# A change to a kernel

A Trainium2 kernel in raw Bass. Each change is traced through the code before it is run; then its result is given, and at the end why.

## The inputs

From the reference program:

~~~python
kernel_name = 'mk_lm_tower_d2_tok_ids4096_r4_d88e54'
~~~

The reference program's inputs, by name, type and shape:

~~~text
x: int32 [2, 1024]
L0_tok_W: float32 [1024, 4100]
L0_tok_b: float32 [1024]
L0_attn_w_down: float32 [128, 1024]
L0_attn_b_down: float32 [128]
L0_attn_w_up: float32 [1024, 128]
L0_attn_b_up: float32 [1024]
L0_attn_gate1: float32 []
L0_attn_hy_in_w: float32 [552, 128]
L0_attn_hy_conv_w: float32 [288, 1, 7]
L0_attn_hy_conv_b: float32 [288]
L0_attn_hy_dt_bias: float32 [4]
L0_attn_hy_A_log: float32 [4]
L0_attn_hy_D: float32 [4]
L0_attn_hy_fcD_w: float32 [4, 256]
L0_attn_hy_norm_w: float32 [256]
L0_attn_hy_out_w: float32 [128, 256]
L0_ffn_base_W: float32 [1024, 1024]
L0_ffn_router_W: float32 [8, 1024]
L0_ffn_lora_A: float32 [8, 1024, 16]
L0_ffn_lora_B: float32 [8, 16, 1024]
L1_attn_W_in: float32 [4096, 1024]
L1_attn_conv_w: float32 [2048, 4]
L1_attn_conv_b: float32 [2048]
L1_attn_Wx: float32 [96, 2048]
L1_attn_dt_ln_w: float32 [64]
L1_attn_b_ln_w: float32 [16]
L1_attn_c_ln_w: float32 [16]
L1_attn_Wdt: float32 [2048, 64]
L1_attn_dt_bias: float32 [2048]
L1_attn_A: float32 [2048, 16]
L1_attn_D_param: float32 [2048]
L1_attn_W_out: float32 [1024, 2048]
L1_ffn_ternary: int8 [1024, 1024]
L1_ffn_scales: float32 [8192]
~~~

## The kernel

This version passes the check below. Parts that the changes do not touch are left out, as marked.

~~~python
import concourse.bass as bass
from concourse import mybir
from contextlib import ExitStack
P = 128
FP = mybir.dt.float32
I32 = mybir.dt.int32
U32 = mybir.dt.uint32
ALU = mybir.AluOpType
ACT = mybir.ActivationFunctionType
HID = 1024
TOK = 2048
ROW = 1024
KT = HID // P
BANK = 512
LN_EPS = 1e-5
ORDER = 4
VOC1 = HID + 1
DIN = 256
DST = 16
TAP_NOW, TAP_BEFORE = 6, 5
EXPERTS, RANK = 8, 16
ER = EXPERTS * RANK
LORA_SCALE = 2.0
CHUNKS = 4
HALF = 256
LN_EXP = "natural_log_exp_and_others"
C_ROW0 = 32
class Steps:
    def __init__(self, engine, sem):
        self.engine, self.sem, self.at, self.reg = engine, sem, 0, None
    def value(self):
        return self.at if self.reg is None else self.reg + self.at
    def link(self, instruction):
        self.mark(instruction)
        self.wait()
    def mark(self, instruction):
        instruction.then_inc(self.sem, 1)
        self.at += 1
    def wait(self):
        self.engine.wait_ge(self.sem, self.value())
def apart(engine, sem):
    engine.sem_inc(sem, 1)
def identity(nc, pool, tile, sem):
    nc.gpsimd.memset(tile, 0.0).then_inc(sem, 1)
    pool.wait_ge(sem, 1)
    nc.gpsimd.affine_select(out=tile, in_=tile, compare_op=ALU.not_equal, fill=1.0, base=0,
                            pattern=[[-1, P]], channel_multiplier=1).then_inc(sem, 1)
def layer0(nc, a, h_dram):
    with ExitStack() as ctx:
        def sb(name, shape, dt=FP):
            return ctx.enter_context(nc.sbuf_tensor(name, shape, dt))
        def sem(name):
            return ctx.enter_context(nc.semaphore(name))
# ... lines 54 to 79 left out
        H = sb("l0_H", [P, 2, 4, HID])
        X = sb("l0_X", [P, 2, HID])
# ... lines 82 to 95 left out
        BC = Bs
        sp = sb("l0_sp", [P, 2, BANK])
# ... lines 98 to 110 left out
        ps = ctx.enter_context(nc.psum_tensor("l0_ps", [P, 8, BANK], FP))
# ... lines 112 to 153 left out
        s_up = sem("l0_up")
# ... lines 155 to 166 left out
        def group(q, last):
            return q // 2, q % 2, (4 + q) % 8 if q < 4 or last else (5, 0)[q % 2]
        def rows(c, tt):
            return h_dram[bass.ds(c * HALF + ((tt // 2) * ROW + (tt % 2) * P), P), :]
# ... lines 171 to 211 left out
            def gather(c, tt):
                pool.wait_ge(s_emb_free, c * 4 + (tt + 1))
                nc.gpsimd.tensor_copy(idx_now[:, tt, :], idx[:, c * 2 + 8 * (tt // 2) + tt % 2, :]).then_inc(s_now, 1)
                pool.wait_ge(s_now, c * 4 + (tt + 1))
                for k in range(ORDER):
                    nc.gpsimd.indirect_dma_start(
                        out=emb[:, tt % 2, k, :], out_offset=None, in_=a["tok_W"],
                        in_offset=bass.IndirectOffsetOnAxis(ap=idx_now[:, tt, k:k + 1], axis=0))\
                        .then_inc(s_emb[tt % 2], 16)
            def up_base(c, tt):
                h = H[:, c % 2, tt, :]
                if c == 0 and tt == 0:
                    pool.wait_ge(s_w, 16 * 11)
                pool.wait_ge(s_x, c * 8 + (tt + 1))
                nc.gpsimd.tensor_tensor(h, h, X[:, tt % 2, :], ALU.add).then_inc(s_hx, 1)
                pool.wait_ge(s_hx, c * 4 + (tt + 1))
                nc.gpsimd.tensor_tensor(h, h, up_b[:], ALU.add).then_inc(s_hb, 1)
# ... lines 229 to 241 left out
            def transposes(tt, base):
                pe.wait_ge(s_x, base + tt + 1)
                for h in range(2):
                    for q in range(4):
                        k = 4 * h + q
                        ins = nc.tensor.transpose(ps[:, 2 * tt + h, P * q:P * q + P],
                                                  X[:, tt % 2, P * k:P * k + P], ident[:])
                    ins.then_inc(s_xt, 1)
            def product(out, parts):
                for n, (lhsT, rhs) in enumerate(parts):
                    ins = nc.tensor.matmul(out, lhsT, rhs, start=(n == 0), stop=(n == len(parts) - 1))
                return ins
            def mixture(q, last=False):
                tt, h, bank = group(q, last)
                product(ps[:, bank, :], [(xTb[:, k, P * tt:P * tt + P], w_base[:, k, BANK * h:BANK * h + BANK])
                                         for k in range(KT)]
                        + [(midT[:, tt, :], w_lora_b[:, BANK * h:BANK * h + BANK])]).then_inc(s_base, 1)
# ... lines 259 to 343 left out
            def inverse_std(tt, base):
                act.wait_ge(s_var, base + tt + 1)
                step.link(nc.scalar.activation(lnv[:, tt:tt + 1], mv[:, tt, 1:2], ACT.Ln, bias=eps[:]))
                nc.scalar.activation(rstd[:, tt:tt + 1], lnv[:, tt:tt + 1], ACT.Exp, scale=-0.5).then_inc(s_rstd, 1)
            def transposed(tt, base, xT):
                for h in range(2):
                    act.wait_ge(s_xt, base + (2 * tt + h + 1))
                    nc.scalar.activation(xT[:, 4 * h:4 * h + 4, P * tt:P * tt + P],
                                         ps[:, 2 * tt + h, :].rearrange("p (k t) -> p k t", t=P), ACT.Copy)\
                        .then_inc(s_xT, 1)
            def embedded(c):
                inverse_std(0, c * 8)
                for tt in range(1, 4):
                    inverse_std(tt, c * 8)
                    transposed(tt - 1, c * 16, xTa)
                transposed(3, c * 16, xTa)
# ... lines 360 to 423 left out
            def mean_var(tt, src):
                for h in range(2):
                    ins = nc.vector.bn_stats(stats[:, tt, h, :], src[:, tt, BANK * h:BANK * h + BANK])
                step.link(ins)
                apart(dve, s_apart_dve)
                nc.vector.bn_aggr(mv[:, tt, :], stats[:, tt, :, :]).then_inc(s_var, 1)
            def normalise(tt, base, src):
                if base + tt >= 2:
                    dve.wait_ge(s_xt, 2 * (base + tt - 1))
                dve.wait_ge(s_rstd, base + tt + 1)
                ts_(X[:, tt % 2, :], src[:, tt, :], mv[:, tt, 0:1], rstd[:, tt:tt + 1], ALU.subtract, ALU.mult)\
                    .then_inc(s_x, 1)
# ... lines 436 to 448 left out
            def mixed(c, q):
                tt, h, bank = group(q, c == CHUNKS - 1)
                half = H[:, c % 2, tt, BANK * h:BANK * h + BANK]
                dve.wait_ge(s_base, c * 8 + q + 1)
                tt_(half, ps[:, bank, :], half, ALU.add).then_inc(s_h2, 1)
# ... lines 454 to 540 left out
FR = mybir.dt.float32r
DI = 2048
DT = DI // P
NS = 16
DT_RANK = 64
B_ROW, C_ROW, SSM = 64, 96, 112
TAPS = 4
RMS_EPS = 1e-6
UNITS = TOK // BANK
COLS = TAPS + 3 + NS
CONV_B, DT_B, D_P, A_0 = TAPS, TAPS + 1, TAPS + 2, TAPS + 3
HB, DL, YB, UB, GB = 0, 4, 5, 6, 7
SX = 6
OUT_ORDER = (2, 3, 0, 1)
OVER_H = 24
REP = 5
FOLDED = (0, 2, 4)
CONV_AT = (0, 2, 5, 6)
DELTA_AT = (3, 4)
PROJECT_AT = (0, 4, 8, 10, 12, 14, 16, 16, 16)
ORDER_Y = (1, 0, 3, 2, 5, 4, 6, 7)
def layer1(nc, a, h_dram, y_dram, out):
    with ExitStack() as ctx:
        def sb(name, shape, dt=FP):
            return ctx.enter_context(nc.sbuf_tensor(name, shape, dt))
        def sem(name):
            return ctx.enter_context(nc.semaphore("l1_" + name))
# ... lines 568 to 577 left out
        halo = sb("l1_halo", [P, DT, TAPS - 1])
# ... lines 579 to 585 left out
        s3 = sb("l1_s3", [P, 4, BANK])
        spl = sb("l1_spl", [P, BANK])
        up = sb("l1_up", [P, TAPS - 1 + BANK])
        acc = sb("l1_acc", [P, 2, BANK])
        stats = sb("l1_stats", [P, 8, 2, 6])
        mv = sb("l1_mv", [P, 8, 2])
        lnv = sb("l1_lnv", [P, 8])
        rstd = sb("l1_rstd", [P, 8])
        ps = ctx.enter_context(nc.psum_tensor("l1_ps", [P, 8, BANK], FP))
        slab_at = -(-nc.sbuf_base // 32) * 32
        slab = sb("l1_slab", [P, 20 * HID + 16])
        def at(name, offset, shape, dt=FP, base=slab_at):
            return nc.alloc_sbuf_tensor_at("l1_" + name, shape, dt, offset=base + offset)
        KB = 1024
        rep = at("rep", 0, [P, 2 * NS, BANK])
        dBu = at("dBu", 64 * KB, [P, 2, 4, BANK])
        H = at("H", 48 * KB, [P, 4, HID])
# ... lines 603 to 605 left out
        wh = at("wh", 0, [P, 2, HID], FR)
        wl = at("wl", 8 * KB, [P, 2, HID], FR)
# ... lines 608 to 620 left out
        delta, du = s3[:, 0:2, :], s3[:, 2:4, :]
        def column(j, n):
            return cols[:, bass.ds(j, 1), n:n + 1].rearrange("p a n -> p (a n)")
        def tile(t, j):
            return t[:, bass.ds(j, 1), :].rearrange("p a n -> p (a n)")
        def slice3(t, j):
            return t[bass.ds(j, 1), :, :].rearrange("a p n -> p (a n)")
        s_const = sem("const")
        s_w = sem("weights")
# ... lines 630 to 644 left out
        s_up = sem("up_in")
        s_edge = sem("edge")
        s_conv = sem("conv")
        s_u = sem("u_s")
        s_sg = sem("sg_s")
# ... lines 650 to 662 left out
        s_spl = sem("spl_s")
        s_delta = sem("delta")
# ... lines 665 to 670 left out
        s_sum = sem("sum")
        s_yt = sem("yt")
        s_y = sem("y")
        s_ys = sem("ys")
        s_fin = [sem(f"fin{n}") for n in range(2)]
        s_hi = sem("hi")
        s_lo = sem("lo")
        s_po = sem("po")
# ... lines 679 to 689 left out
        def rows(dram, K, t):
            return dram[K * BANK + t * P:K * BANK + (t + 1) * P, :]
        def norms_before(K):
            return 4 * (min(K + 2, UNITS) + K)
        def tiles(engine, body, first, last):
            for j in range(first):
                body(j, j % 2, j, False)
            with engine.Fori(0, (last - first) // 2) as jj:
                for par in range(2):
                    body(jj * 2 + (first + par), (first + par) % 2, first, False)
            for j in range(last, DT):
                body(j, j % 2, first, j == DT - 1)
        @block.sync
        def _(sp):
            for dst, name in ((cols, "cols"), (ln_w, "ln_w")):
                sp.dma_start(dst[:], a[name]).then_inc(s_w, 16)
            def norm_loads(K, before, tiles_=range(4)):
                for t in tiles_:
                    if t >= 2:
                        sp.wait_ge(s_xt, 2 * (before + t - 1))
                    sp.dma_start(Hn[:, t % 2, :], rows(h_dram, K, t)).then_inc(s_hn[t % 2], 16)
            def w_u(K, i):
                sp.dma_start(ring[:, 0, :], slice3(a["w_in"], i)).then_inc(s_winu, 16)
            def w_g(K, i):
                sp.dma_start(ring[:, 1, :], slice3(a["w_in"], i + DT)).then_inc(s_wing, 16)
# ... lines 715 to 725 left out
            for K in range(UNITS):
# ... lines 727 to 734 left out
                def tile_transfers(j, par, early, last, K=K, more=more):
                    m = K * DT + j
                    if early >= 1:
                        sp.wait_ge(s_y, m)
                        sp.dma_start(slice3(y_dram, m - 1), tile(u, j - 1)).then_inc(s_ys, 16)
                    if last is not True and not (isinstance(j, int) and j >= DT - 2):
                        sp.wait_ge(s_dl, m + 2)
                        sp.dma_start(w_dt[:], slice3(a["w_dt"], j + 2)).then_inc(s_wdt, 16)
                    if more and early >= 1:
                        sp.wait_ge(s_pu, m + DT)
                        w_u(K + 1, j)
                        sp.wait_ge(s_pg, m + DT)
                        w_g(K + 1, j)
                tiles(sp, tile_transfers, 4, 14)
                sp.wait_ge(s_y, K * DT + DT)
                sp.dma_start(slice3(y_dram, K * DT + DT - 1), tile(u, DT - 1)).then_inc(s_ys, 16)
                for j in range(DT):
                    sp.wait_ge(s_ys, 16 * (K * DT + j + 1))
                    if j >= 2:
                        sp.wait_ge(s_lo, K * DT + j - 1)
                    sp.dma_start(yr[:, j % 2, :], y_dram[K * DT + j, :, :]).then_inc(s_fin[j % 2], 16)
                    sp.dma_start(wr[:, j % 4, :], a["w_out"][j, :, :]).then_inc(s_fin[j % 2], 16)
                    if j % 4 == 1:
                        t = j // 4
                        sp.dma_start(H[:, t, :], rows(h_dram, K, t)).then_inc(s_hl, 16)
                def tern_loads(k, K=K):
                    if k >= 2:
                        sp.wait_ge(s_wf, K * KT + k - 1)
                    sp.dma_start(tern[:, k % 2, :].bitcast(I32), a["tern"][k, :, :]).then_inc(s_tern[k % 2], 16)
                    sp.dma_start(srow[:, k % 2, :], a["scales"][k, :].partition_broadcast(P)).then_inc(s_tern[k % 2], 16)
# ... lines 765 to 795 left out
                def gated(j, K=K):
                    pool.wait_ge(s_yt, K * DT + j + 2)
                    nc.gpsimd.tensor_tensor(tile(u, j), tile(u, j), tile(sg, j), ALU.mult).then_inc(s_y, 1)
                def fold(j, n, K=K):
                    p = FOLDED[n]
                    pool.wait_ge(s_g, (K * DT + j) * 8 + (p + 3))
                    nc.gpsimd.tensor_tensor(g[:, p % 4, 0, :], g[:, p % 4, 0, :], g[:, p % 4, 1, :], ALU.add)\
                        .then_inc(s_gs, 1)
# ... lines 804 to 822 left out
        def _(pe):
            pe.sem_inc(s_sum, 8)
            pe.wait_ge(s_const, 11)
            def transposes(t, src, x_done):
                pe.wait_ge(s_x, x_done)
                for h in range(2):
                    for q in range(4):
                        k = 4 * h + q
                        ins = nc.tensor.transpose(ps[:, 2 * t + h, P * q:P * q + P],
                                                  src[:, t % 2, P * k:P * k + P], ident[:])
                    ins.then_inc(s_xt, 1)
            def product(out_, parts):
                for n, (lhsT, rhs) in enumerate(parts):
                    ins = nc.tensor.matmul(out_, lhsT, rhs, start=(n == 0), stop=(n == len(parts) - 1))
                return ins
            def project_step(K, i, s):
                m = K * DT + i
                slot, bank, k = (0, UB, s) if s < KT else (1, GB, s - KT)
                if s == 0:
                    pe.wait_ge(s_winu, m * 16 + 16)
                    pe.wait_ge(s_up, m + 1)
                if s == KT:
                    pe.wait_ge(s_wing, m * 16 + 16)
                    pe.wait_ge(s_sg, m + 1)
                ins = nc.tensor.matmul(ps[:, bank, :], ring[:, slot, P * k:P * k + P], xT[:, k, :],
                                       start=(k == 0), stop=(k == KT - 1))
                if k == KT - 1:
                    ins.then_inc((s_pu, s_pg)[slot], 1)
            def dt_product(K, j):
                m = K * DT + j
                pe.wait_ge(s_wdt, m * 16 + 16)
                if not (K == 0 and isinstance(j, int) and j == 0):
                    pe.wait_ge(s_delta, m)
                product(ps[:, DL, :], [(w_dt[:], ssm[0:DT_RANK, :])]).then_inc(s_dl, 1)
# ... lines 857 to 869 left out
            def dt_b_c(K):
                w = w_x if K else w_x0
                pe.wait_ge(s_wx, K * 16 + 16)
                pe.wait_ge(s_u, K * DT + DT + 1)
                product(ps[0:SSM, SX, :], [(w[:, j, :], u[:, j, :]) for j in range(DT)]).then_inc(s_ssm, 1)
            def mean_squares(K):
                pe.wait_ge(s_sqr, K + 1)
                product(ps[0:SSM, SX + 1, :], [(block1[:], sqr[:])]).then_inc(s_ms, 1)
            dt_b_c(0)
            mean_squares(0)
            for K in range(UNITS):
# ... lines 881 to 893 left out
                def y_sums(j, par, early, last, K=K, more=more):
                    m = K * DT + j
                    for at_, p in enumerate(ORDER_Y):
# ... lines 897 to 903 left out
                        if p in FOLDED:
                            pe.wait_ge(s_gs, m * len(FOLDED) + (FOLDED.index(p) + 1))
                        else:
                            pe.wait_ge(s_g, m * 8 + (p + 3))
# ... lines 908 to 912 left out
                if more:
                    for s in range(2 * KT):
                        project_step(K + 1, DT - 1, s)
                pe.wait_ge(s_yt, K * DT + DT + 1)
                if more:
                    pe.wait_ge(s_up, (K + 2) * DT + 1)
                    pe.wait_ge(s_sg, (K + 2) * DT + 1)
                def split_products(parts, w, first, last):
                    for t in range(4):
                        xh_, xl_ = parts(t)
                        for n, (l, r) in enumerate(((xh_, 0), (xh_, 1), (xl_, 0))):
                            for h in range(2):
                                ins = nc.tensor.matmul(ps[:, 2 * t + h, :], l, w[r][:, BANK * h:BANK * h + BANK],
                                                       start=(first and n == 0), stop=(last and n == 2))
                    return ins
                for j in range(DT):
                    pe.wait_ge(s_lo, K * DT + j + 1)
                    split_products(lambda t: (yh[:, j % 2, P * t:P * t + P], yl[:, j % 2, P * t:P * t + P]),
                                   (wh[:, j % 2, :], wl[:, j % 2, :]), j == 0, j == DT - 1).then_inc(s_po, 1)
                if more:
                    pe.wait_ge(s_h3, K * 4 + 1)
                    dt_b_c(K + 1)
# ... lines 935 to 959 left out
        def _(act):
# ... lines 961 to 967 left out
            def inverse_std(t, done):
                act.wait_ge(s_var, done)
                step.link(nc.scalar.activation(lnv[:, t:t + 1], mv[:, t, 1:2], ACT.Ln, bias=eps5[:]))
                nc.scalar.activation(rstd[:, t:t + 1], lnv[:, t:t + 1], ACT.Exp, scale=-0.5).then_inc(s_rstd, 1)
            def transposed(t, dst, done):
                for h in range(2):
                    act.wait_ge(s_xt, done + 2 * t + h + 1)
                    nc.scalar.activation(dst[:, 4 * h:4 * h + 4, P * t:P * t + P],
                                         ps[:, 2 * t + h, :].rearrange("p (k t) -> p k t", t=P), ACT.Copy)\
                        .then_inc(s_xT, 1)
            def softplus(K, j, part):
                if part == 0:
                    act.wait_ge(s_dl, K * DT + j + 1)
                    step.link(nc.scalar.activation(spl[:], ps[:, DL, :], ACT.Abs, bias=column(j, DT_B)))
                elif part == 1:
                    step.link(nc.scalar.activation(spl[:], spl[:], ACT.Exp, scale=-1.0))
                else:
                    nc.scalar.activation(spl[:], spl[:], ACT.Ln, bias=1.0).then_inc(s_spl, 1)
            def take_u(K, i):
                m = K * DT + i
                act.wait_ge(s_pu, m + 1)
                act.wait_ge(s_edge, m + 1)
                nc.scalar.activation(up[:, TAPS - 1:], ps[:, UB, :], ACT.Copy).then_inc(s_up, 1)
            def silu_gate(K, i):
                m = K * DT + i
                act.wait_ge(s_pg, m + 1)
                if K:
                    act.wait_ge(s_y, m - DT + 1)
                nc.scalar.activation(tile(sg, i), ps[:, GB, :], ACT.Silu).then_inc(s_sg, 1)
            def silu_u(K, i):
                m = K * DT + i
                act.wait_ge(s_conv, m + 1)
                if K:
                    act.wait_ge(s_ys, (m - DT + 1) * 16)
                nc.scalar.activation(tile(u, i), acc[:, 0, :], ACT.Silu, bias=column(i, CONV_B)).then_inc(s_u, 1)
            nc.scalar.preload_act_table_set(LN_EXP)
            for t in range(4):
                inverse_std(t, t + 1)
                transposed(t, xh, 0)
            def high_weights(i, slot):
                act.wait_ge((s_winu, s_wing)[slot], 16 * i + 16)
                nc.scalar.activation(wh[:, slot, :], ring[:, slot, :], ACT.Copy).then_inc(s_wh[slot], 1)
            def project_0(i, more):
                take_u(0, i)
                if more:
                    high_weights(i + 1, 0)
                silu_gate(0, i)
                if more:
                    high_weights(i + 1, 1)
                silu_u(0, i)
            high_weights(0, 0)
            high_weights(0, 1)
            nc.scalar.preload_act_table(ACT.Silu)
            with act.Fori(0, DT - 1) as i:
                project_0(i, True)
            project_0(DT - 1, False)
            nc.scalar.preload_act_table_set(LN_EXP)
            for t in range(4):
                inverse_std(t, 4 + t + 1)
                transposed(t, xT, 8)
            def inverse_rms(K):
                act.wait_ge(s_ssm, K + 1)
                nc.scalar.activation(sqr[:], ps[0:SSM, SX, :], ACT.Square).then_inc(s_sqr, 1)
                act.wait_ge(s_ms, K + 1)
                step.link(nc.scalar.activation(rr[:], ps[0:SSM, SX + 1, :], ACT.Ln, scale=rlen[:], bias=eps6[0:SSM, :]))
                nc.scalar.activation(rr[:], rr[:], ACT.Exp, scale=-0.5).then_inc(s_rr, 1)
            inverse_rms(0)
            for K in range(UNITS):
                more = K + 1 < UNITS
                act.wait_ge(s_ssmn, K + 1)
                if K:
                    act.wait_ge(s_fl, K * KT)
                nc.scalar.activation(sh[:], ssm[:], ACT.Copy).then_inc(s_sh, 1)
                for part in range(3):
                    softplus(K, 0, part)
                for n in range(0, 2 * NS, 2):
                    act.wait_ge(s_bp, K * 2 * NS + n + 1)
                    if K and n == OVER_H:
                        act.wait_ge(s_out, K * 64)
                    nc.scalar.activation(rep[:, n, :], ps[:, REP + n % 3, :], ACT.Copy).then_inc(s_repa, 1)
                def decays(j, par, early, last, K=K, more=more):
                    m = K * DT + j
                    act.wait_ge(s_delta, m + 1)
                    for n in range(NS):
                        if n % 2 == 0:
                            act.wait_ge(s_g, m * 8 + (n // 2 + 1))
                        nc.scalar.activation(ps[:, HB + n % 4, :], delta[:, par, :], ACT.Exp, scale=column(j, A_0 + n))\
                            .then_inc(s_dA, 1)
                        if n == 3 and more and early >= 2:
                            if early >= 3:
                                silu_u(K + 1, j - 3)
                            silu_gate(K + 1, j - 2)
                            nc.scalar.preload_act_table_set(LN_EXP)
                        if 4 <= n < 7 and not last:
                            softplus(K, j + 1, n - 4)
                        if n == 13 and more and early >= 1:
                            take_u(K + 1, j - 1)
                for j in range(4):
                    decays(j, j % 2, j, False)
                at_, pairs = step.at, 5
                with act.Fori(0, pairs) as jj:
                    step.reg = jj * 4
                    for par in range(2):
                        decays(jj * 2 + (4 + par), par, 4, False)
                assert step.at == at_ + 4
                step.reg, step.at = None, at_ + 4 * pairs
                decays(DT - 2, 0, 4, False)
                decays(DT - 1, 1, 4, True)
                def high(j, K=K):
                    act.wait_ge(s_fin[j % 2], K * 256 + (j // 2) * 32 + 32)
                    if j >= 2:
                        act.wait_ge(s_po, K * DT + j - 1)
                    elif K:
                        act.wait_ge(s_pf, K * KT)
                    nc.scalar.activation(yh[:, j % 2, :], yr[:, j % 2, :], ACT.Copy)
                    nc.scalar.activation(wh[:, j % 2, :], wr[:, j % 4, :], ACT.Copy).then_inc(s_hi, 1)
                if more:
                    silu_u(K + 1, DT - 3)
                    silu_gate(K + 1, DT - 2)
                    take_u(K + 1, DT - 1)
                    silu_u(K + 1, DT - 2)
                high(0)
                high(1)
                if more:
                    silu_gate(K + 1, DT - 1)
                    silu_u(K + 1, DT - 1)
                nc.scalar.preload_act_table_set(LN_EXP)
                for j in range(2, DT):
                    high(j)
# ... lines 1097 to 1120 left out
        def _(dve):
# ... lines 1122 to 1128 left out
            def mean_var(t, src):
                for h in range(2):
                    ins = nc.vector.bn_stats(stats[:, t, h, :], src[:, BANK * h:BANK * h + BANK])
                step.link(ins)
                nc.vector.bn_aggr(mv[:, t, :], stats[:, t, :, :]).then_inc(s_var, 1)
            def project_norm(K, v0, tiles_=range(4)):
                for t in tiles_:
                    dve.wait_ge(s_hn[t % 2], K * 32 + (t // 2) * 16 + 16)
                    mean_var(t, Hn[:, t % 2, :])
                    dve.wait_ge(s_rstd, v0 + t + 1)
                    ts_(Hn[:, t % 2, :], Hn[:, t % 2, :], mv[:, t, 0:1], rstd[:, t:t + 1], ALU.subtract, ALU.mult)\
                        .then_inc(s_x, 1)
            def normalise_dt_b_c(K):
                dve.wait_ge(s_sqr, K + 1)
                ts_(raw[:], ps[0:SSM, SX, :], ln_w[:], None, ALU.mult).then_inc(s_raw, 1)
                dve.wait_ge(s_raw, K + 1)
                dve.wait_ge(s_rr, K + 1)
                tt_(ssm[:], raw[:], rr[:], ALU.mult).then_inc(s_ssmn, 1)
            def edge(K, i):
                if K % 2:
                    nc.vector.tensor_copy(up[:, 0:TAPS - 1], tile(halo, i)).then_inc(s_edge, 1)
                else:
                    nc.vector.memset(up[:, 0:TAPS - 1], 0.0).then_inc(s_edge, 1)
            def conv(K, i, part, last=False):
                m = K * DT + i
                if part == 0:
                    dve.wait_ge(s_up, m + 2)
                    dve.wait_ge(s_edge, m + 1)
                    step.mark(ts_(acc[:, 1, :], up[:, 0:BANK], column(i, 0), None, ALU.mult))
                elif part < TAPS - 1:
                    step.wait()
                    step.mark(stt(acc[:, 1, :], up[:, part:part + BANK], column(i, part), acc[:, 1, :], ALU.mult, ALU.add))
                else:
                    if K % 2 == 0:
                        nc.vector.tensor_copy(tile(halo, i), up[:, BANK:BANK + TAPS - 1])
                    step.wait()
                    dve.wait_ge(s_u, m + 1)
                    stt(acc[:, 0, :], up[:, 3:3 + BANK], column(i, 3), acc[:, 1, :], ALU.mult, ALU.add).then_inc(s_conv, 1)
                    if not last:
                        edge(K, i + 1)
            def make_delta(K, j, par, part):
                m = K * DT + j
                if part == 0:
                    dve.wait_ge(s_spl, m + 1)
                    step.mark(ts_(delta[:, par, :], ps[:, DL, :], column(j, DT_B), 0.0, ALU.add, ALU.max))
                else:
                    step.wait()
                    tt_(delta[:, par, :], delta[:, par, :], spl[:], ALU.add).then_inc(s_delta, 1)
            def finish_y(K, j):
                m = K * DT + j
                dve.wait_ge(s_sum, m * 8 + 16)
                stt(tile(u, j), tile(u, j), column(j, D_P), ps[:, YB, :], ALU.mult, ALU.add).then_inc(s_yt, 1)
            def low(dst, src, high, sem_):
                tt_(dst, src, high.bitcast(FP), ALU.subtract).then_inc(sem_, 1)
            def low_ssm(K):
                dve.wait_ge(s_sh, K + 1)
                low(sl[:], ssm[:], sh[:], s_sl)
            def low_tiles(x0, ts=range(4)):
                for t in ts:
                    for h in range(2):
                        dve.wait_ge(s_xT, x0 + 2 * t + h + 1)
                        part = lambda x: x[:, 4 * h:4 * h + 4, P * t:P * t + P]
                        low(part(xl), ps[:, 2 * t + h, :].rearrange("p (k t) -> p k t", t=P), part(xh), s_xl)
            def low_weights(i, slot):
                dve.wait_ge(s_wh[slot], i + 1)
                low(wl[:, slot, :], ring[:, slot, :], wh[:, slot, :], s_wl[slot])
            project_norm(0, 0)
            low_weights(0, 0)
            low_weights(0, 1)
            low_tiles(0)
            edge(0, 0)
            at_, per = step.at, TAPS - 1
            with dve.Fori(0, DT - 1) as i:
                step.reg = i * per
                low_weights(i + 1, 0)
                for part in range(TAPS):
                    conv(0, i, part)
                low_weights(i + 1, 1)
            step.reg, step.at = None, at_ + per * (DT - 1)
            for part in range(TAPS):
                conv(0, DT - 1, part, last=True)
            project_norm(1, 4)
            normalise_dt_b_c(0)
            for K in range(UNITS):
                more = K + 1 < UNITS
                hf = K % 2
                if K == 0:
                    low_ssm(0)
                make_delta(K, 0, 0, 0)
                make_delta(K, 0, 0, 1)
                for n in range(1, 2 * NS, 2):
                    dve.wait_ge(s_bp, K * 2 * NS + n + 1)
                    if K and n == OVER_H + 1:
                        dve.wait_ge(s_out, K * 64)
                    nc.vector.tensor_copy(rep[:, n, :], ps[:, REP + n % 3, :]).then_inc(s_repd, 1)
                dve.wait_ge(s_repa, K * NS + NS)
                if more:
                    edge(K + 1, 0)
                def scan_tile(j, par, early, last, K=K, more=more, hf=hf):
                    m = K * DT + j
                    def scan(n):
                        dve.wait_ge(s_dA, m * NS + (n + 1))
                        if n % 4 == 0:
                            dve.wait_ge(s_dBu, m * 4 + (n // 4 + 1))
                        init = state[:, bass.ds(j, 1), n:n + 1].rearrange("p a n -> p (a n)") if hf else 0.0
                        nc.vector.tensor_tensor_scan(ps[:, HB + n % 4, :], ps[:, HB + n % 4, :],
                                                     dBu[:, (n // 4) % 2, n % 4, :], init, ALU.mult, ALU.add)\
                            .then_inc(s_scan, 1)
                    for p in range(8):
                        scan(2 * p)
                        scan(2 * p + 1)
                        if p == 1 and early >= 1:
                            finish_y(K, j - 1)
                        if p in CONV_AT and more and early >= 2:
                            conv(K + 1, j - 2, CONV_AT.index(p))
                        if p in DELTA_AT and not last:
                            make_delta(K, j + 1, 1 - par, DELTA_AT.index(p))
                        dve.wait_ge(s_sum, m * 8 + (ORDER_Y.index((p + 4) % 8) + 1 + (8 if p >= 4 else 0)))
                        dve.wait_ge(s_scan, m * NS + (2 * p + 2 + 8))
                        h2 = ps[:, HB + 2 * (p % 2):HB + 2 * (p % 2) + 2, :]
                        if hf == 0:
                            nc.vector.tensor_copy(state[:, bass.ds(j, 1), 2 * p:2 * p + 2],
                                                  h2[:, :, BANK - 1:BANK].rearrange("p n a -> p a n"))
                        tt_(g[:, p % 4, :, :], h2, rep[:, NS + 2 * p:NS + 2 * p + 2, :], ALU.mult).then_inc(s_g, 1)
                for j in range(4):
                    scan_tile(j, j % 2, j, False)
                at_, pairs = step.at, 5
                per = 2 * (1 + (TAPS - 1 if more else 0))
                with dve.Fori(0, pairs) as jj:
                    step.reg = jj * per
                    for par in range(2):
# ... lines 1260 to 1263 left out
                scan_tile(DT - 1, 1, 4, True)
                finish_y(K, DT - 1)
                if more:
                    for i in (DT - 2, DT - 1):
                        for part in range(TAPS):
                            conv(K + 1, i, part, last=(i == DT - 1))
                for j in range(DT):
                    if j >= 2:
                        dve.wait_ge(s_po, K * DT + j - 1)
                    dve.wait_ge(s_hi, K * DT + j + 1)
                    tt_(yl[:, j % 2, :], yr[:, j % 2, :], yh[:, j % 2, :].bitcast(FP), ALU.subtract)
                    low(wl[:, j % 2, :], wr[:, j % 4, :], wh[:, j % 2, :], s_lo)
                dve.wait_ge(s_po, K * DT + DT)
                dve.wait_ge(s_hl, K * 64 + 64)
                for t in (3, 0, 1, 2):
# ... lines 1279 to 1315 left out
def layouts(x, L0_tok_W, L0_tok_b, L0_attn_w_down, L0_attn_b_down, L0_attn_w_up, L0_attn_b_up, L0_attn_gate1,
# ... lines 1317 to 1320 left out
    P, DIN, DST, HD = 128, 256, 16, 64
    def k_tiles(w_t):
        return w_t.reshape(-1, P, w_t.shape[1]).transpose(1, 0, 2)
    def channels(v):
        return v.reshape((-1, P) + v.shape[1:]).swapaxes(0, 1)
# ... lines 1326 to 1339 left out
    def apart(v):
        return np.concatenate([v[:DST], np.zeros_like(v[:DST]), v[DST:]])
# ... lines 1342 to 1350 left out
    conv = np.concatenate([L0_attn_hy_conv_w[:, 0, :], L0_attn_hy_conv_b[:, None]], axis=1)
# ... lines 1352 to 1354 left out
def layouts1(L1_attn_W_in, L1_attn_conv_w, L1_attn_conv_b, L1_attn_Wx, L1_attn_dt_ln_w, L1_attn_b_ln_w,
# ... lines 1356 to 1358 left out
    P, DI, NS, RANK = 128, 2048, 16, 64
    f = L1_attn_W_in.dtype
    def channels(v):
        return v.reshape(-1, P, v.shape[1]).swapaxes(0, 1)
    def rows_padded(w):
        return np.concatenate([w[:RANK + NS], np.zeros((NS,) + w.shape[1:], f), w[RANK + NS:]], axis=0)
# ... lines 1365 to 1375 left out
def tower(nc, a, out):
    h_dram = nc.dram_tensor("residual", (TOK, HID), FP).ap()
    layer0(nc, a, h_dram)
    y_dram = nc.dram_tensor("gated_y", (UNITS * DT, P, BANK), FP).ap()
    layer1(nc, a, h_dram, y_dram, out)
def kernel(**inputs):
# ... lines 1382 to 1387 left out
    a = {name: nc.dram_tensor(f"in_{name}", v.shape, mybir.dt.from_np(v.dtype), kind="ExternalInput").ap()
         for name, v in arrays.items()}
    out = nc.dram_tensor("out", (TOK, HID), FP, kind="ExternalOutput").ap()
# ... lines 1391 to 1394 left out
~~~

## The check

Each version is built for the chip and then run in the instruction-level simulator with its race detector on. The run must end, and the outputs must be finite and agree with the reference within bounds. A version can fail by a data race, a semaphore race, a deadlock, NaN or inf, wrong values, a read of memory that it has not written, or a refusal by the build. The simulator fills memory that was never written with NaN and refuses most reads of bytes that still belong to an earlier tile.

## Change 1, to the kernel above

~~~diff
--- before.py
+++ after.py
@@ -555,9 +555,9 @@
 OVER_H = 24
 REP = 5
 FOLDED = (0, 2, 4)
-CONV_AT = (0, 2, 5, 6)
-DELTA_AT = (3, 4)
-PROJECT_AT = (0, 4, 8, 10, 12, 14, 16, 16, 16)
+CONV_AT = (4, 5, 6)
+DELTA_AT = 3
+PROJECT_AT = (0, 8, 8, 10, 12, 14, 16, 16, 16)
 ORDER_Y = (1, 0, 3, 2, 5, 4, 6, 7)
 def layer1(nc, a, h_dram, y_dram, out):
     with ExitStack() as ctx:
@@ -586,7 +586,6 @@
         s3 = sb("l1_s3", [P, 4, BANK])
         spl = sb("l1_spl", [P, BANK])
         up = sb("l1_up", [P, TAPS - 1 + BANK])
-        acc = sb("l1_acc", [P, 2, BANK])
         stats = sb("l1_stats", [P, 8, 2, 6])
         mv = sb("l1_mv", [P, 8, 2])
         lnv = sb("l1_lnv", [P, 8])
@@ -623,6 +622,8 @@
             return cols[:, bass.ds(j, 1), n:n + 1].rearrange("p a n -> p (a n)")
         def tile(t, j):
             return t[:, bass.ds(j, 1), :].rearrange("p a n -> p (a n)")
+        def acc_bank(K):
+            return UB if K else YB
         def slice3(t, j):
             return t[bass.ds(j, 1), :, :].rearrange("a p n -> p (a n)")
         s_const = sem("const")
@@ -840,7 +841,7 @@
                 slot, bank, k = (0, UB, s) if s < KT else (1, GB, s - KT)
                 if s == 0:
                     pe.wait_ge(s_winu, m * 16 + 16)
-                    pe.wait_ge(s_up, m + 1)
+                    pe.wait_ge(s_u, m + 1)
                 if s == KT:
                     pe.wait_ge(s_wing, m * 16 + 16)
                     pe.wait_ge(s_sg, m + 1)
@@ -913,22 +914,27 @@
                 if more:
                     for s in range(2 * KT):
                         project_step(K + 1, DT - 1, s)
-                pe.wait_ge(s_yt, K * DT + DT + 1)
-                if more:
-                    pe.wait_ge(s_up, (K + 2) * DT + 1)
-                    pe.wait_ge(s_sg, (K + 2) * DT + 1)
-                def split_products(parts, w, first, last):
+                def split_products(parts, w, first, last, free=None):
                     for t in range(4):
+                        if free:
+                            free(t)
                         xh_, xl_ = parts(t)
                         for n, (l, r) in enumerate(((xh_, 0), (xh_, 1), (xl_, 0))):
                             for h in range(2):
                                 ins = nc.tensor.matmul(ps[:, 2 * t + h, :], l, w[r][:, BANK * h:BANK * h + BANK],
                                                        start=(first and n == 0), stop=(last and n == 2))
                     return ins
+                def scan_banks_free(t, K=K, more=more):
+                    if t == YB // 2:
+                        pe.wait_ge(s_yt, K * DT + DT + 1)
+                    if t == UB // 2 and more:
+                        pe.wait_ge(s_u, (K + 2) * DT + 1)
+                        pe.wait_ge(s_sg, (K + 2) * DT + 1)
                 for j in range(DT):
                     pe.wait_ge(s_lo, K * DT + j + 1)
                     split_products(lambda t: (yh[:, j % 2, P * t:P * t + P], yl[:, j % 2, P * t:P * t + P]),
-                                   (wh[:, j % 2, :], wl[:, j % 2, :]), j == 0, j == DT - 1).then_inc(s_po, 1)
+                                   (wh[:, j % 2, :], wl[:, j % 2, :]), j == 0, j == DT - 1,
+                                   scan_banks_free if j == 0 else None).then_inc(s_po, 1)
                 if more:
                     pe.wait_ge(s_h3, K * 4 + 1)
                     dt_b_c(K + 1)
@@ -975,19 +981,28 @@
                     nc.scalar.activation(dst[:, 4 * h:4 * h + 4, P * t:P * t + P],
                                          ps[:, 2 * t + h, :].rearrange("p (k t) -> p k t", t=P), ACT.Copy)\
                         .then_inc(s_xT, 1)
-            def softplus(K, j, part):
+            def softplus(K, j, par, part):
                 if part == 0:
                     act.wait_ge(s_dl, K * DT + j + 1)
+                    step.mark(nc.scalar.activation(delta[:, par, :], ps[:, DL, :], ACT.Relu, bias=column(j, DT_B)))
+                elif part == 1:
                     step.link(nc.scalar.activation(spl[:], ps[:, DL, :], ACT.Abs, bias=column(j, DT_B)))
-                elif part == 1:
+                elif part == 2:
                     step.link(nc.scalar.activation(spl[:], spl[:], ACT.Exp, scale=-1.0))
                 else:
-                    nc.scalar.activation(spl[:], spl[:], ACT.Ln, bias=1.0).then_inc(s_spl, 1)
+                    nc.scalar.activation(ps[:, DL, :], spl[:], ACT.Ln, bias=1.0).then_inc(s_spl, 1)
             def take_u(K, i):
                 m = K * DT + i
                 act.wait_ge(s_pu, m + 1)
-                act.wait_ge(s_edge, m + 1)
-                nc.scalar.activation(up[:, TAPS - 1:], ps[:, UB, :], ACT.Copy).then_inc(s_up, 1)
+                act.wait_ge(s_conv, m)
+                act.wait_ge(s_u, m + 1)
+                step.mark(nc.scalar.activation(up[:, TAPS - 1:], ps[:, UB, :], ACT.Copy))
+                if K % 2:
+                    step.link(nc.scalar.activation(up[:, 0:TAPS - 1], tile(halo, i), ACT.Copy))
+                else:
+                    step.link(nc.scalar.activation(tile(halo, i), ps[:, UB, BANK - TAPS + 1:BANK], ACT.Copy))
+                nc.scalar.activation(ps[:, acc_bank(K), :], ps[:, UB, :], ACT.Copy, scale=column(i, TAPS - 1))\
+                    .then_inc(s_up, 1)
             def silu_gate(K, i):
                 m = K * DT + i
                 act.wait_ge(s_pg, m + 1)
@@ -999,7 +1014,7 @@
                 act.wait_ge(s_conv, m + 1)
                 if K:
                     act.wait_ge(s_ys, (m - DT + 1) * 16)
-                nc.scalar.activation(tile(u, i), acc[:, 0, :], ACT.Silu, bias=column(i, CONV_B)).then_inc(s_u, 1)
+                nc.scalar.activation(tile(u, i), ps[:, acc_bank(K), :], ACT.Silu, bias=column(i, CONV_B)).then_inc(s_u, 1)
             nc.scalar.preload_act_table_set(LN_EXP)
             for t in range(4):
                 inverse_std(t, t + 1)
@@ -1018,8 +1033,11 @@
             high_weights(0, 0)
             high_weights(0, 1)
             nc.scalar.preload_act_table(ACT.Silu)
+            at_, per = step.at, 2
             with act.Fori(0, DT - 1) as i:
+                step.reg = i * per
                 project_0(i, True)
+            step.reg, step.at = None, at_ + per * (DT - 1)
             project_0(DT - 1, False)
             nc.scalar.preload_act_table_set(LN_EXP)
             for t in range(4):
@@ -1038,8 +1056,8 @@
                 if K:
                     act.wait_ge(s_fl, K * KT)
                 nc.scalar.activation(sh[:], ssm[:], ACT.Copy).then_inc(s_sh, 1)
-                for part in range(3):
-                    softplus(K, 0, part)
+                for part in range(4):
+                    softplus(K, 0, 0, part)
                 for n in range(0, 2 * NS, 2):
                     act.wait_ge(s_bp, K * 2 * NS + n + 1)
                     if K and n == OVER_H:
@@ -1054,23 +1072,23 @@
                         nc.scalar.activation(ps[:, HB + n % 4, :], delta[:, par, :], ACT.Exp, scale=column(j, A_0 + n))\
                             .then_inc(s_dA, 1)
                         if n == 3 and more and early >= 2:
-                            if early >= 3:
-                                silu_u(K + 1, j - 3)
+                            silu_u(K + 1, j - 2)
                             silu_gate(K + 1, j - 2)
                             nc.scalar.preload_act_table_set(LN_EXP)
-                        if 4 <= n < 7 and not last:
-                            softplus(K, j + 1, n - 4)
-                        if n == 13 and more and early >= 1:
+                        if 3 <= n < 7 and not last:
+                            softplus(K, j + 1, 1 - par, n - 3)
+                        if n == 8 and more and early >= 1:
                             take_u(K + 1, j - 1)
                 for j in range(4):
                     decays(j, j % 2, j, False)
                 at_, pairs = step.at, 5
+                per = 2 * (3 + (2 if more else 0))
                 with act.Fori(0, pairs) as jj:
-                    step.reg = jj * 4
+                    step.reg = jj * per
                     for par in range(2):
                         decays(jj * 2 + (4 + par), par, 4, False)
-                assert step.at == at_ + 4
-                step.reg, step.at = None, at_ + 4 * pairs
+                assert step.at == at_ + per
+                step.reg, step.at = None, at_ + per * pairs
                 decays(DT - 2, 0, 4, False)
                 decays(DT - 1, 1, 4, True)
                 def high(j, K=K):
@@ -1082,10 +1100,9 @@
                     nc.scalar.activation(yh[:, j % 2, :], yr[:, j % 2, :], ACT.Copy)
                     nc.scalar.activation(wh[:, j % 2, :], wr[:, j % 4, :], ACT.Copy).then_inc(s_hi, 1)
                 if more:
-                    silu_u(K + 1, DT - 3)
+                    silu_u(K + 1, DT - 2)
                     silu_gate(K + 1, DT - 2)
                     take_u(K + 1, DT - 1)
-                    silu_u(K + 1, DT - 2)
                 high(0)
                 high(1)
                 if more:
@@ -1144,36 +1161,24 @@
                 dve.wait_ge(s_raw, K + 1)
                 dve.wait_ge(s_rr, K + 1)
                 tt_(ssm[:], raw[:], rr[:], ALU.mult).then_inc(s_ssmn, 1)
-            def edge(K, i):
-                if K % 2:
-                    nc.vector.tensor_copy(up[:, 0:TAPS - 1], tile(halo, i)).then_inc(s_edge, 1)
-                else:
-                    nc.vector.memset(up[:, 0:TAPS - 1], 0.0).then_inc(s_edge, 1)
-            def conv(K, i, part, last=False):
+            def no_past(K):
+                nc.vector.memset(up[:, 0:TAPS - 1], 0.0).then_inc(s_edge, 1)
+                dve.wait_ge(s_edge, K // 2 + 1)
+            def conv(K, i, part):
                 m = K * DT + i
+                acc = ps[:, acc_bank(K), :]
                 if part == 0:
                     dve.wait_ge(s_up, m + 2)
-                    dve.wait_ge(s_edge, m + 1)
-                    step.mark(ts_(acc[:, 1, :], up[:, 0:BANK], column(i, 0), None, ALU.mult))
-                elif part < TAPS - 1:
-                    step.wait()
-                    step.mark(stt(acc[:, 1, :], up[:, part:part + BANK], column(i, part), acc[:, 1, :], ALU.mult, ALU.add))
-                else:
-                    if K % 2 == 0:
-                        nc.vector.tensor_copy(tile(halo, i), up[:, BANK:BANK + TAPS - 1])
-                    step.wait()
-                    dve.wait_ge(s_u, m + 1)
-                    stt(acc[:, 0, :], up[:, 3:3 + BANK], column(i, 3), acc[:, 1, :], ALU.mult, ALU.add).then_inc(s_conv, 1)
-                    if not last:
-                        edge(K, i + 1)
-            def make_delta(K, j, par, part):
-                m = K * DT + j
-                if part == 0:
-                    dve.wait_ge(s_spl, m + 1)
-                    step.mark(ts_(delta[:, par, :], ps[:, DL, :], column(j, DT_B), 0.0, ALU.add, ALU.max))
                 else:
                     step.wait()
-                    tt_(delta[:, par, :], delta[:, par, :], spl[:], ALU.add).then_inc(s_delta, 1)
+                tap = stt(acc, up[:, part:part + BANK], column(i, part), acc, ALU.mult, ALU.add)
+                if part < TAPS - 2:
+                    step.mark(tap)
+                else:
+                    tap.then_inc(s_conv, 1)
+            def make_delta(K, j, par):
+                dve.wait_ge(s_spl, K * DT + j + 1)
+                tt_(delta[:, par, :], ps[:, DL, :], delta[:, par, :], ALU.add).then_inc(s_delta, 1)
             def finish_y(K, j):
                 m = K * DT + j
                 dve.wait_ge(s_sum, m * 8 + 16)
@@ -1196,17 +1201,17 @@
             low_weights(0, 0)
             low_weights(0, 1)
             low_tiles(0)
-            edge(0, 0)
-            at_, per = step.at, TAPS - 1
+            no_past(0)
+            at_, per = step.at, TAPS - 2
             with dve.Fori(0, DT - 1) as i:
                 step.reg = i * per
                 low_weights(i + 1, 0)
-                for part in range(TAPS):
+                for part in range(TAPS - 1):
                     conv(0, i, part)
                 low_weights(i + 1, 1)
             step.reg, step.at = None, at_ + per * (DT - 1)
-            for part in range(TAPS):
-                conv(0, DT - 1, part, last=True)
+            for part in range(TAPS - 1):
+                conv(0, DT - 1, part)
             project_norm(1, 4)
             normalise_dt_b_c(0)
             for K in range(UNITS):
@@ -1214,16 +1219,15 @@
                 hf = K % 2
                 if K == 0:
                     low_ssm(0)
-                make_delta(K, 0, 0, 0)
-                make_delta(K, 0, 0, 1)
+                make_delta(K, 0, 0)
                 for n in range(1, 2 * NS, 2):
                     dve.wait_ge(s_bp, K * 2 * NS + n + 1)
                     if K and n == OVER_H + 1:
                         dve.wait_ge(s_out, K * 64)
                     nc.vector.tensor_copy(rep[:, n, :], ps[:, REP + n % 3, :]).then_inc(s_repd, 1)
                 dve.wait_ge(s_repa, K * NS + NS)
-                if more:
-                    edge(K + 1, 0)
+                if more and K % 2:
+                    no_past(K + 1)
                 def scan_tile(j, par, early, last, K=K, more=more, hf=hf):
                     m = K * DT + j
                     def scan(n):
@@ -1239,10 +1243,10 @@
                         scan(2 * p + 1)
                         if p == 1 and early >= 1:
                             finish_y(K, j - 1)
-                        if p in CONV_AT and more and early >= 2:
-                            conv(K + 1, j - 2, CONV_AT.index(p))
-                        if p in DELTA_AT and not last:
-                            make_delta(K, j + 1, 1 - par, DELTA_AT.index(p))
+                        if p in CONV_AT and more and early >= 1:
+                            conv(K + 1, j - 1, CONV_AT.index(p))
+                        if p == DELTA_AT and not last:
+                            make_delta(K, j + 1, 1 - par)
                         dve.wait_ge(s_sum, m * 8 + (ORDER_Y.index((p + 4) % 8) + 1 + (8 if p >= 4 else 0)))
                         dve.wait_ge(s_scan, m * NS + (2 * p + 2 + 8))
                         h2 = ps[:, HB + 2 * (p % 2):HB + 2 * (p % 2) + 2, :]
@@ -1253,7 +1257,7 @@
                 for j in range(4):
                     scan_tile(j, j % 2, j, False)
                 at_, pairs = step.at, 5
-                per = 2 * (1 + (TAPS - 1 if more else 0))
+                per = 2 * (TAPS - 2) if more else 0
                 with dve.Fori(0, pairs) as jj:
                     step.reg = jj * per
                     for par in range(2):
@@ -1264,9 +1268,8 @@
                 scan_tile(DT - 1, 1, 4, True)
                 finish_y(K, DT - 1)
                 if more:
-                    for i in (DT - 2, DT - 1):
-                        for part in range(TAPS):
-                            conv(K + 1, i, part, last=(i == DT - 1))
+                    for part in range(TAPS - 1):
+                        conv(K + 1, DT - 1, part)
                 for j in range(DT):
                     if j >= 2:
                         dve.wait_ge(s_po, K * DT + j - 1)
~~~

### Trace

1. Hunks in order.
 - Constants: `CONV_AT` becomes three places, `DELTA_AT` a scalar 3, `PROJECT_AT` puts u-steps 0..7 first.
 - `acc` (SBUF) goes; `acc_bank(K)` gives YB=5 for K=0, UB=6 otherwise.
 - `project_step` waits on `s_u`, not `s_up`.
 - `split_products` gains `free`; the waits on YB and UB/GB move to t=2 and t=3.
 - `softplus` has four parts: Relu into `delta`, Ln into bank DL=4.
 - `take_u` waits on `s_conv` and `s_u`, writes `up` and its edge or `halo`, and the scaled last tap into the acc bank.
 - `silu_u` reads that bank. Step counts change on ACT.
 - `decays`: `silu_u` for j-2, softplus at n=3..6, `take_u` at n=8.
 - DVE: `no_past`, a three-part `conv`, a one-part `make_delta`, new step counts, `conv` for j-1.

2. Counts of units. `take_u(K+1, j-1)` runs for j=1..15, giving 0..14, and the tail gives 15. `silu_u(K+1, j-2)` runs for j=2..15, giving 0..13, and the tail gives 14 and 15. `conv(K+1, j-1)` gives 0..14, then 15. Each tile occurs once, so `s_up`, `s_conv` and `s_u` advance once per tile as before.

3. Step counts on ACT. `take_u` makes one mark and one link for either parity: 2. Prologue `per = 2` agrees. `softplus` makes a mark and two links: 3. Two tiles give `2 * (3 + 2)`, or 6 when not `more`; the assert holds. On DVE, `conv` marks parts 0 and 1; the prologue has `TAPS - 2` = 2 and a pair 4. With `more` false `per` is 0 and no step wait is built in that loop. The DVE closing lines after the loop are left out.

4. Is UB free when PE writes it? For K≥1 the bank is product, then accumulator, then input to Silu. `s_u` starts at 1 (`dt_b_c` waits for `K * DT + DT + 1`). `project_step(K+1, j-1)` waits for `(K+1)*16 + j`, which is Silu of j-2. `take_u` of j-1 waits `s_pu`; `conv` waits `s_up` m+2; `silu_u` waits `s_conv` m+1. PE, ACT, DVE, ACT, PE is a closed chain, so no two engines meet in bank 6.

5. In-place work inside `take_u`. The copy to `up` is marked, the halo or edge copy is linked, and `link` waits for the total of both. The last `ACT.Copy` then overwrites UB after both reads. Its operands are PSUM fp32 in and out with a `[P,1]` scale; the Trainium skill's ScalarE page gives scale as an immediate or per-partition pointer. `conv` takes `up` from SBUF and acc from PSUM: one PSUM tensor input, within the limit that the PSUM page states.

6. `up` overwritten under a reader? `act.wait_ge(s_conv, m)` puts it after the last tap of the previous tile. Edge values: K=0 uses zeros from `no_past(0)`, `s_edge` 1. K=1 takes `halo`, written by ACT in K=0 for every tile. `no_past(2)` runs at the start of iteration K=1, after `conv(1, 15)`, waiting for 2//2+1 = 2. K=2 writes only `up[:, 3:]`, so the zeros remain; K=3 writes the edge again. Values agree with the old halo, which held the last three columns.

7. Bank YB in unit 0. Transposes of unit 0 use bank 5 at t=2, h=1, and `low_tiles(0)` reads it. `take_u(0, 0)` waits `s_pu`, whose product needs the low halves; the PE wait for them is left out. Afterwards the unit 1 transposes write bank 5. They need `s_x`, hence `s_rstd`, signalled by ACT after `silu_u(0, 15)` in a strict FIFO. The existing `high` already publishes `yh` through the later `s_hi`, so this order is one the code relies on; the path goes through a later ACT completion and is not loose.

8. Relu into `delta[:, 1 - par]` at tile j, n=3. The old occupant is delta of j-1, read by ACT itself and by Pool for `du`. Does anything order Pool's read? At n=2 ACT waits `s_g >= m*8 + 2`. With two starting counts (`fold` waits p+3), that is all eight of tile m-1. Those follow its scans, which wait `s_dBu` up to `m*4`, and dBu is made from `du`. The Pool lines are left out, but the printed waits order it. `spl` is now touched by ACT only.

9. Bank DL. Relu and Abs read it, links wait for both, Exp runs, Ln writes it, `s_spl` rises, DVE adds into `delta` and raises `s_delta`; `dt_product` waits `s_delta` m. The DVE add has one PSUM input. Relu(x)+ln(1+exp(-|x|)) equals the former expression.

10. Deadlock in a middle tile, j=6. ACT issues exps 0..3, then `silu_u` of 4. That needs `conv` 4 (DVE, tile 5) and the store of y 4, made in `tile_transfers(5)`; `silu_gate` of 4 already needed that y at this place. SP reaches it after the weight loads of tile 4, which wait for product 3. Next softplus waits `s_dl` for tile 7. Before, ACT stopped there after exp 4, now after exp 3: either way DVE can finish p=0 and p=1 only, so PE is offered the same progress. The place of `dt_product` in `y_sums` is left out.

11. Same tile, n=8. ACT stops for `s_pu` of product 5. PE issues steps 0..7 in its first slot, waiting for Silu 4, already issued at n=3. Even if they stood behind the first y-sum, that needs p=1 only. Then exp 9 follows, scan 9, and `conv` at p=4 finds `s_up`. `make_delta` at p=3 needs Ln from n=6; DVE needs exp 7 there anyway. No cycle.

12. Tail. ACT does `silu_u(14)` before `take_u(15)`, as the product's `s_u` wait requires. `conv(15)` precedes DVE's waits for `s_hi`, so `silu_u(15)` behind `high(1)` can finish.

13. Split products without the early waits. At t=0, banks 0 and 1 need tile 15's scans over. PE first waits `s_lo`, which follows `s_hi`, `s_fin` and SP's wait for all `s_y`: every sum and `s_yt` is behind that. Bank 5 waits `s_yt`; banks 6 and 7 wait `s_u` and `s_sg`, including `silu_u(15)`. Banks closed.

14. Tables and space. Relu is in every set; Silu is followed by `preload_act_table_set(LN_EXP)` before Exp and Ln. SBUF shrinks by 4 KiB per partition, and `slab_at` follows `sbuf_base`. Another user of `acc`, or a further alias of `s3`, would stand in left-out lines.

15. Weighing: no fault was found. The riskiest access is ACT's early Relu into `delta`, closed by `act.wait_ge(s_g, m * 8 + (n // 2 + 1))` at n=2; next is UB reused as accumulator, closed by `pe.wait_ge(s_u, m + 1)`. The forecast is a pass, with the remaining doubt in hidden positions of `y_sums` and the Pool loop.

Verdict before the run: it passes the check (chance of passing: 80 in 100).

### Result

The version failed with a semaphore race.

~~~text
SemaphoreRace: SP (I-3441) increments semaphore 206:l1_ys from 16 to 32 and is not ordered after Activation (I-9771)'s wait for it >= 16, which can be met by SP (I-3433) (incremented it to 16) and also by this update: on hardware the wait may pass after either.
~~~

## Trying a fix

Activation waits for `s_ys` at 16 in `silu_u(1, 0)`; I-3433 stores y tile 0 and gives 16, I-3441 stores tile 1 and gives 32. The change moved this wait from tile 3 to tile 2 (`silu_u(K + 1, j - 2)`). SP's store of tile 1 needs only `s_y` 2, hence `finish_y` at p=1 of tile 2, hence exp 3, which ACT issues before the wait. SP never waits for the first store either, so the second increment is ordered after neither. A repair must order each store after the earlier ones. Delaying `silu_u` would starve `pe.wait_ge(s_u, m + 1)`. SP therefore waits for the counted stores first, also before the store of tile 15, against which `silu_u(K + 1, DT - 2)` has the same slip. A unit's first store already follows the closing waits of the previous unit.

~~~diff
--- before.py
+++ after.py
@@ -738,4 +738,6 @@
                     if early >= 1:
                         sp.wait_ge(s_y, m)
+                        if early >= 2:
+                            sp.wait_ge(s_ys, (m - 1) * 16)
                         sp.dma_start(slice3(y_dram, m - 1), tile(u, j - 1)).then_inc(s_ys, 16)
                     if last is not True and not (isinstance(j, int) and j >= DT - 2):
@@ -749,4 +751,5 @@
                 tiles(sp, tile_transfers, 4, 14)
                 sp.wait_ge(s_y, K * DT + DT)
+                sp.wait_ge(s_ys, (K * DT + DT - 1) * 16)
                 sp.dma_start(slice3(y_dram, K * DT + DT - 1), tile(u, DT - 1)).then_inc(s_ys, 16)
                 for j in range(DT):
~~~

Before store m-1 there are exactly m-1 earlier stores, so `(m - 1) * 16` is their full count; every later increment then follows those that ACT's wait counts. The stores waited for are already issued and need nothing further from SP, so no cycle arises. The loop's register expression has the form already used for `s_ys` on ACT. The remaining risk is a second race or a wrong wait hidden behind this first stop, likely in left-out Pool or PE lines. Chance of passing: 77 in 100.

The patched version passed the check.

The run confirms that ordering each store after the earlier ones clears the race; the patched version was not run on a chip. The patch cures the fault and gives up the overlap of consecutive stores of y. The wait before store 15 was not tested alone. Store 1 does not need "only `s_y` 2": SP first passes `s_dl` 3 and `s_pu` and `s_pg` 17. "SP never waits" holds between the stores; the loop over `yr` waits later. Nor "must" a repair order each store after the earlier ones: separate semaphores for the stores in flight would also meet the rule.

## Why change 1 failed

An increment that a wait did not count is safe when it is ordered after that wait, or after the increments that the wait counted. The message applies this rule, and the Trainium skill's DMA page supports it: partial completions of two DMAs in flight can fill one count. By that page a chip could be harmed: Silu may overwrite a tile of `u` that its store still reads. Before the change, this wait stood one tile later, at tile 3.

The trace in hindsight. Step 10 is where it went wrong. It took `silu_u` of 4 at tile 6 and said it needs "the store of y 4, made in `tile_transfers(5)`", asking only whether that store is ever issued. It assumed that a count of 80 on `s_ys` means that store 4 has landed.

Store 5 raises the same semaphore. It becomes ready after `finish_y(K, j - 1)`, p == 1 of tile 6, about when ACT reaches the wait. Setting `sp.dma_start(slice3(y_dram, m - 1), tile(u, j - 1)).then_inc(s_ys, 16)` beside `act.wait_ge(s_ys, (m - DT + 1) * 16)` would have shown two stores open on one count. The patched version lets SP issue store 5 only once stores 0 to 4 have landed. Step 2 had already recorded the shift to j-2 and recounted tiles only.

Step 10 also names only product 3 for SP's tile 4. `sp.wait_ge(s_dl, m + 2)` there needs dt products up to 5 as well.

To carry over. When a change moves a wait on a DMA semaphore earlier, check which later DMAs on that semaphore can already be issued; each is safe when it is ordered after the wait or after the increments that the wait counts, or uses another semaphore.
